# A change to a kernel

A Trainium2 kernel in raw Bass. Each change is traced through the code before it is run; then its result is given, and at the end why.

## The inputs

From the reference program:

~~~python
kernel_name = 'mk_seq_postln_d1_jaxref_r8_41af75'
~~~

The reference program's inputs, by name, type and shape:

~~~text
L0_attn_hidden_states: float32 [8, 512, 128]
L0_attn_W_in: float32 [512, 128]
L0_attn_conv_w: float32 [256, 4]
L0_attn_conv_b: float32 [256]
L0_attn_log_dt: float32 [256]
L0_attn_log_A_real: float32 [256, 8]
L0_attn_A_imag: float32 [256, 8]
L0_attn_C_re: float32 [256, 8]
L0_attn_C_im: float32 [256, 8]
L0_attn_D: float32 [256]
L0_attn_W_out: float32 [128, 256]
L0_ffn_gate_w: float32 [8, 128]
L0_ffn_gate_b: float32 [8]
L0_ffn_expert_bias: float32 [8]
L0_ffn_w1: float32 [8, 128, 512]
L0_ffn_b1: float32 [8, 512]
L0_ffn_w2: float32 [8, 512, 128]
L0_ffn_b2: float32 [8, 128]
~~~

## The kernel

This version passes the check below. Parts that the changes do not touch are left out, as marked.

~~~python
import math
from contextlib import ExitStack
import numpy as np
import concourse.bass as bass
from concourse import mybir
F32 = mybir.dt.float32
I32 = mybir.dt.int32
U32 = mybir.dt.uint32
ALU = mybir.AluOpType
ACT = mybir.ActivationFunctionType
AX = mybir.AxisListType
P = 128
BATCH, SEQ, DM = 8, 512, 128
CHAN, STATES, TAPS = 256, 8, 4
EXPERTS, DFF = 8, 512
TOKENS = BATCH * SEQ
CHUNK = P
CHUNKS = SEQ // CHUNK
TILES = TOKENS // P
PAIRS = TILES // 2
GH = 8
STRIPS, STRIP = 4, 32
PAIR = GH // STRIPS
GROUPS = CHAN // GH
LAGS = CHUNKS - 1
SCOLS = LAGS * BATCH
KLEN = CHUNK + 1
KROW = 2 * CHUNK
BLOCKS = TILES + EXPERTS - 1
# ... lines 30 to 35 left out
KINDS = EXPERTS + 1
MANY = 1000.0
EARLY_QUADS = 5
EARLY_BLOCKS = 12
assert EARLY_BLOCKS <= 4 * EARLY_QUADS - (EXPERTS - 1) and EARLY_BLOCKS % 4 == 0
QUADS = TILES // 4
ROW = DM + 4
TOKEN_COL = DM
NO_TOKEN = 1 << 17
FCH = DFF // P
EPS = 1e-5
MAGIC = float(1.5 * 2 ** 23)
TWO_PI = 6.2831850
QUARTER = float(math.pi / 2)
TURN = float(1.0 / (2.0 * math.pi))
T_SLOTS = 8
LAG_ORDER = (3, 1, 2)
X_BANKS, Z_BANKS = (0, 1, 4, 5), (2, 3, 6, 7)
# ... lines 54 to 59 stand in the diff
    if not isinstance(count, int) or count > 0:
        engine.wait_ge(semaphore, count)
def wait_apart(engine, semaphore, count):
    if not isinstance(count, int) or count > 0:
        engine.wait_ge(semaphore, count)
        engine.nop(nofuse=True)
def build(nc, hidden_t, w_in_t, conv_w, conv_b, states, d_skip, w_out, gate_w_t,
# ... lines 67 to 69 left out
    toeplitz = bass.AP(kext.tensor, 0, [[1, P], [KROW, CHAN], [1, CHUNK]])
# ... lines 71 to 73 left out
    with ctx:
        def sb(name, shape, dt=F32):
            return ctx.enter_context(nc.sbuf_tensor(name, shape, dt))
        def sem(name):
            return ctx.enter_context(nc.semaphore(name))
        banks = ctx.enter_context(nc.psum_tensor("banks", [P, 8 * 512], F32))
        bank = [banks[:, i * 512:(i + 1) * 512] for i in range(8)]
        def backwards(i, at, count):
            return bass.AP(banks[:, :].tensor, i * 512 + at, [[8 * 512, P], [CHUNK, count], [-1, CHUNK]])
        X = sb("X", [P, CHAN, TILES])
        Z = sb("Z", [P, CHAN, TILES])
        BR = sb("BR", [P, 3 * 4096])
        CR = sb("CR", [P, GROUPS * KLEN])
        TR = sb("TR", [P, T_SLOTS * GH * CHUNK])
        RE = sb("RE", [P, 4096 + 3840])
        RW, EN = RE[:, 0:4096], RE[:, 4096:]
# ... lines 90 to 98 left out
        XT = sb("XT", [P, A_BATCH, XPAD + SEQ])
# ... lines 100 to 102 left out
        BC = Wx[:, :, :].rearrange("p t c -> p (t c)").rearrange("p (k m c) -> p k m c", k=2, m=4)
# ... lines 104 to 119 left out
        ident = sb("ident", [P, P])
        LATE = 2048 + 384
        before = Win[:, 2 * GH * SCOLS:]
        ones = EN[:, 2048:2176]
        w_out_d = cbias[:, :]
        centre = sb("centre", [P, DM + EXPERTS])
        Wo = Wx[:, :, :].rearrange("p t c -> p (t c)")[:, 0:2 * (DM + EXPERTS)].rearrange("p (j c) -> p j c", j=2)
        gwT = sb("gwT", [P, EXPERTS])
        gbias = sb("gbias", [P, 3, EXPERTS])
        XG = EN[:, 2816:3328].rearrange("p (k h t) -> p k h t", k=2, h=GH)
        YT = EN[:, 3328:3840].rearrange("p (k c) -> p k c", k=2)
        GT = RW[:, 0:2048].rearrange("p (s k c) -> p s k c", s=2, k=4)
        square = RW[:, 2048:2048 + DM]
# ... lines 133 to 137 left out
        LG = EN[:, 3712:3744].rearrange("p (k e) -> p k e", k=4)
        first = EN[:, 3744:3776].rearrange("p (k e) -> p k e", k=4)
        top = EN[:, 3776:3784].rearrange("p (i k) -> p i k", i=2)
        def late(at, shape, dt=F32):
            view = CR[:, LATE + 768 + at:LATE + 768 + at + shape]
            return view if dt == F32 else view.bitcast(dt)
        pos = late(216, 4 * X1_RING, U32).rearrange("p (s k) -> p s k", s=X1_RING)
# ... lines 145 to 151 stand in the diff
        base = EN[:, 2624:2624 + KINDS]
        bexpf = late(136, BLOCKS + 1)
        bexp = late(176, BLOCKS + 1, I32)
        cnt = late(400, 6 * KINDS).rearrange("p (i e) -> p i e", e=KINDS)
# ... lines 156 to 163 stand in the diff
        B1 = BR[:, 8192:8192 + EXPERTS * FCH]
        B2 = CR[:, 0:1024].rearrange("p (e d) -> p e d", e=EXPERTS)
        rows_home = X[:, :, :].rearrange("p c t -> p (c t)")
        XS = rows_home[:, 0:ROWS_RING * ROW].rearrange("p (s c) -> p s c", s=ROWS_RING)
        F = rows_home[:, 2048:2048 + OUT_RING * DM].rearrange("p (s c) -> p s c", s=OUT_RING)
        stage_home = Z[:, :, :].rearrange("p t c -> p (t c)")
        WS = stage_home[:, 0:STAGE_RING * DFF].rearrange("p (s c) -> p s c", s=STAGE_RING)
        HT = stage_home[:, 2048:2048 + DEEP * DFF].rearrange("p (s c) -> p s c", s=DEEP)
        XsT = stage_home[:, 4096:4096 + DEEP * P].rearrange("p (s c) -> p s c", s=DEEP)
        est = stage_home[:, 4608:4608 + DEEP * 6].rearrange("p (s c) -> p s c", s=DEEP)
        emv = stage_home[:, 4640:4640 + DEEP * 2].rearrange("p (s c) -> p s c", s=DEEP)
        esd = stage_home[:, 4648:4648 + DEEP]
        ers = stage_home[:, 4652:4652 + DEEP]
        x_pairs = X[:, :, :].rearrange("p c (h j b) -> p c h j b", h=2, b=BATCH)
# ... lines 178 to 196 left out
        s_vstep = sem("vector_step")
# ... lines 198 to 239 left out
        s_sq = sem("squares_summed")
        s_sqrt = sem("root_table_loaded")
        s_sd = sem("deviation_ready")
        s_rs = sem("scale_ready")
        s_x1 = sem("x1_ready")
        s_lg = sem("logits_ready")
        s_top = sem("maxima_ready")
        s_empty = sem("empty_rows_ready")
# ... lines 248 to 253 stand in the diff
        s_first = sem("block_rows_ready")
# ... lines 255 to 260 stand in the diff
        s_ext = sem("slots_t_copied")
        s_up = sem("hidden_summed")
        s_ws = [sem(f"first_weights_staged{k}") for k in range(STAGE_RING)]
        s_b1 = sem("first_biases_loaded")
        s_ht = sem("hidden_ready")
        s_dn = sem("expert_out_summed")
        s_f1 = sem("residual_added_to_block")
# ... lines 268 to 277 left out
        def block_of(step, behind):
            n = step - behind
            return n if 0 <= n < BLOCKS else None
        def table_values(engine, which, n, last):
            return nc.values_load_multi_w_load_instructions(
                which[0:1, n:n + 4], engines=[engine.engine], min_val=0, max_val=last,
                skip_runtime_bounds_check_because="the table is counted on the chip and clamped to its range")[1]
# ... lines 285 to 295 left out
        def stage_weights(queue, n, e):
            wait_past(queue, s_up, n - (STAGE_RING - 1))
            queue.dma_start(WS[:, n % STAGE_RING, :], w1.rearrange("e d f -> (e d) f")[bass.ds(e * P, P), :])\
                 .then_inc(s_ws[n % STAGE_RING], 16)
# ... lines 300 to 304 left out
        def _(sp):
            sp.dma_start(prm[:, :, :], states).then_inc(s_params, 16)
            sp.dma_start(cw_row[:, :], conv_w.rearrange("t c -> (t c)").unsqueeze(0)).then_inc(s_cw, 16)
            for b in range(2, A_BATCH):
                load_batch(sp, b)
            sp.dma_start(cbias[:, :], conv_b.to_broadcast([P, CHAN])).then_inc(s_cb, 16)
            sp.dma_start(dskip[:, :], d_skip).then_inc(s_late, 16)
            sp.dma_start(gwT[:, :], gate_w_t).then_inc(s_late, 16)
            sp.dma_start(gbias[:, 0, :], gate_b.to_broadcast([P, EXPERTS])).then_inc(s_late, 16)
            sp.dma_start(gbias[:, 1, :], expert_bias.to_broadcast([P, EXPERTS])).then_inc(s_late, 16)
# ... lines 315 to 326 left out
            for b in range(A_BATCH, BATCH):
# ... lines 328 to 330 left out
                sp.dma_start(rows_of[:, filled:filled + turns, :],
                             empties.unsqueeze(1).to_broadcast([P, turns, FILL_ROWS * ROW])).then_inc(s_fill, 16)
# ... lines 333 to 337 left out
            def load_toeplitz(r, k):
# ... lines 339 to 341 left out
                sp.dma_start(Tring[:, k, :, :], toeplitz[:, bass.ds(group * GH, GH), :]).then_inc(s_t[k], 16)
# ... lines 343 to 350 left out
            sp.dma_start(B1, b1).then_inc(s_b1, 16)
            sp.dma_start(W2.rearrange("p e q -> p (e q)"), w2).then_inc(s_ew, 16)
            sp.dma_start(B2.rearrange("p e d -> p (e d)"), b2.to_broadcast([P, EXPERTS * DM])).then_inc(s_ew, 16)
            for n in range(QUADS - A_BATCH):
                sp.wait_ge(s_o, n * 4 + 4)
                load_batch(sp, n)
            last_row = EMPTY_ROW
            def load_slots(n, row):
                slot, turn = n % ROWS_RING, n // ROWS_RING
                if turn:
                    old = n - ROWS_RING
# ... lines 362 to 367 stand in the diff
            for n in range(EARLY_QUADS):
                sp.wait_ge(s_sc[(n + A_BATCH) % BATCH], 64)
            for n in range(4):
                load_slots(n, rows[n])
            for g in range(4, BLOCKS, 4):
                if g == EARLY_BLOCKS:
                    sp.wait_ge(s_be2, 2)
                    sp.wait_ge(s_first, 2)
                    for n in range(EARLY_QUADS, QUADS):
                        sp.wait_ge(s_sc[(n + A_BATCH) % BATCH], 64)
                rows = table_values(sp, first_row, g, last_row)
                experts = table_values(sp, bexp, g, EXPERTS - 1)
                for k in range(min(4, BLOCKS - g)):
                    load_slots(g + k, rows[k])
                    stage_weights(sp, g + k, experts[k])
            for k in range(OUT_RING):
                sp.wait_ge(s_out[k], 16 * ((BLOCKS - 1 - k) // OUT_RING + 1))
        @block.gpsimd
        def _(pool):
            nc.gpsimd.memset(XT[:, :, 0:XPAD], 0.0).then_inc(s_pad, 1)
            nc.gpsimd.iota(jrow[:, :], [[1, KLEN]], base=0, channel_multiplier=0, allow_small_or_imprecise_dtypes=True)
            nc.gpsimd.iota(tau[:, :], [[CHUNK, LAGS]], base=CHUNK - 1, channel_multiplier=-1,
# ... lines 390 to 396 left out
            nc.gpsimd.affine_select(out=mask16[:, :], in_=mask16[:, :], compare_op=ALU.is_ge, fill=0.0, base=0,
                                    pattern=[[-STRIP // 2, 2], [-STRIP, STRIPS], [-STATES, PAIR]], channel_multiplier=1).then_inc(s_pstep, 1)
            pool.wait_ge(s_pstep, 3)
            nc.gpsimd.affine_select(out=mask16[:, :], in_=mask16[:, :], compare_op=ALU.is_ge, fill=0.0, base=STATES - 1,
                                    pattern=[[STRIP // 2, 2], [STRIP, STRIPS], [STATES, PAIR]], channel_multiplier=-1).then_inc(s_pstep, 1)
            pool.wait_ge(s_pstep, 4)
            nc.gpsimd.tensor_tensor(mask8[:, :], mask16[:, 0:GH], mask16[:, GH:2 * GH], ALU.add).then_inc(s_const, 1)
# ... lines 404 to 409 left out
            nc.gpsimd.affine_select(out=ident[:, :], in_=ident[:, :], compare_op=ALU.is_equal, fill=0.0, base=0,
                                    pattern=[[-1, P]], channel_multiplier=1).then_inc(s_const, 1)
            def group_tables(r, k):
# ... lines 413 to 416 left out
                nc.gpsimd.tensor_tensor(
                    BC[:, k, 0:LAGS, :].rearrange("p m (s r n) -> p (m s) r n", s=STRIPS, r=2),
                    Btab[:, :, :, :, :, one].rearrange("p m s r n g -> p (m s) r (n g)"),
                    falls.unsqueeze(2).to_broadcast([P, LAGS * STRIPS, 2, PAIR * STATES]), ALU.mult).then_inc(s_bc, 1)
            pool.wait_ge(s_c, 2)
            nc.gpsimd.memset(ones, 1.0)
            nc.gpsimd.iota(erow, [[-1, EXPERTS]], base=EXPERTS, channel_multiplier=0, allow_small_or_imprecise_dtypes=True)
            def up_or_down(view, first_up, step_up, first_down, step_down):
                pairs = view.rearrange("p (q r) -> p r q", r=2)
                for r, at, step in ((0, first_up, step_up), (1, first_down, step_down)):
                    nc.gpsimd.iota(pairs[:, r, :], [[step, EXPERTS // 2]], base=at, channel_multiplier=0,
                                   allow_small_or_imprecise_dtypes=True)
            up_or_down(ebase, 0, REGION, 1 - REGION, -REGION)
            up_or_down(free_row, 0, REGION, 1 - REGION, -REGION)
            up_or_down(base[:, 0:EXPERTS], 0, REGION, REGION - P, REGION)
            up_or_down(back[:, 0:EXPERTS], -P, 0, P, 0)
            nc.gpsimd.memset(base[:, EXPERTS:], float(EMPTY_ROW))
            nc.gpsimd.memset(back[:, EXPERTS:], 0.0)
            nc.gpsimd.memset(row_steps[:, :, EXPERTS:], 0.0)
            for r, step in ((0, P), (1, -P)):
                nc.gpsimd.iota(row_steps[:, :, 0:EXPERTS].rearrange("p b (q r) -> p r b q", r=2)[:, r, :, :],
                               [[step, BLOCKS + 1], [0, EXPERTS // 2]], base=0, channel_multiplier=0,
# ... lines 439 to 447 stand in the diff
            for k in range(2):
                group_tables(0, k)
            with pool.Fori(1, GROUPS // 2) as r:
                for k in range(2):
                    group_tables(r, k)
            def dispatch(s):
                at = quad_of(s, 0)
                if at:
                    n, slot, batch = at
                    wait_apart(pool, s_pos, n + 1)
                    wait_apart(pool, s_x1, n + 1)
                    if n == 0:
                        pool.wait_ge(s_rconst, 1)
                        pool.wait_ge(s_fill, 16 * len(FILLS))
                    for k in range(4):
# ... lines 463 to 468 stand in the diff
            nc.gpsimd.iota(x1_tokens[:, :, TOKEN_COL].bitcast(U32), [[P, TILES]], base=0, channel_multiplier=1)\
              .then_inc(s_rconst, 1)
            for s in range(QUADS):
                dispatch(s)
            for n in range(BLOCKS):
                slot = n % OUT_RING
                wait_apart(pool, s_f7, n + 1)
                pool.indirect_dma_start(
                    out_rows, bass.IndirectOffsetOnAxis(XS[:, n % ROWS_RING, TOKEN_COL:TOKEN_COL + 1].bitcast(U32), 0),
                    F[:, slot, :], None, bounds_check=TOKENS - 1, oob_is_err=False).then_inc(s_out[slot], 16)
        @block.scalar
        def _(act):
# ... lines 481 to 490 left out
            def c_decay(groups):
                for g in groups:
                    last = nc.scalar.activation(Ctab[:, g, :], jrow[:, :], ACT.Exp, scale=sm[:, AR, g:g + 1])
                last.then_inc(s_ce, 1)
# ... lines 495 to 499 left out
            def keep_z(i, k):
                n = i * 4 + k
                act.wait_ge(s_a, n + 1)
                nc.scalar.activation(z_pairs[:, :, k % 2, :, bass.ds(i * 2 + k // 2, 1)].rearrange("p c j b -> p j (c b)"),
                                     bank[Z_BANKS[k]][:, :].rearrange("p (j c) -> p j c", j=2), ACT.Copy).then_inc(s_z, 1)
            def state_sines(i):
                for q, scale, bias in ((1, TWO_PI, 0.0), (0, -TWO_PI, quarter[:, :])):
                    rows = Btab[:, LAG_ORDER[i] - 1, :, q, :, :].rearrange("p s n g -> p s (n g)")
                    act.wait_ge(s_bt, i * 2 + 2)
                    nc.scalar.activation(rows, rows, ACT.Sin, scale=scale, bias=bias).then_inc(s_bs, 1)
# ... lines 510 to 515 left out
            def c_turns(half):
                act.wait_ge(s_phi, 1)
                for g in range(half * 16, half * 16 + 16):
                    last = nc.scalar.activation(turnsC[:, g, :], jrow[:, :], ACT.Identity, scale=sm[:, TURNS, g:g + 1],
                                                bias=sm[:, PHI, g:g + 1])
                last.then_inc(s_cl, 1)
# ... lines 522 to 551 left out
            def group_input(r, k):
                g = r * 2 + k
                wait_past(act, s_tm, g - 1)
                nc.scalar.activation(XG[:, k, :, :], X[:, bass.ds(g * GH, GH), :], ACT.Silu).then_inc(s_xg, 1)
            def group_product(r, k):
                g = r * 2 + k
                wait_past(act, s_y, g - 1)
                nc.scalar.activation(BC[:, k, LAGS, :], Ctab[:, bass.ds(g, 1), 1:KLEN].rearrange("p g j -> p (g j)"),
                                     ACT.Copy).then_inc(s_cc, 1)
                act.wait_ge(s_tm, g + 1)
                later_first = backwards(k, CHUNK - 1, 2)
                nc.scalar.activation(YT[:, k, :].rearrange("p (j u) -> p j u", j=2), later_first, ACT.Copy).then_inc(s_yt, 1)
# ... lines 564 to 581 left out
            def copy_gated(s):
                at = quad_of(s, 0)
                if at:
                    n, slot, batch = at
                    wait_past(act, s_o, n * 4 - 4)
                    for j in range(2 if n else 1):
                        act.wait_ge(s_tp, n * 4 + (j * 2 + 2))
                        nc.scalar.activation(GT[:, slot, j * 2:j * 2 + 2, :].rearrange("p k c -> p (k c)"), bank[j],
                                             ACT.Copy).then_inc(s_gt, 1)
            def squares(s):
                at = quad_of(s, 1)
                if at:
                    n, slot, batch = at
                    wait_past(act, s_rs, n - 1)
                    for k in range(4):
                        act.wait_ge(s_o, n * 4 + (k // 2 * 2 + 2))
                        wait_past(act, s_sq, n * 4 + k)
                        nc.scalar.activation(square, projected(slot, k)[:, 0:DM], ACT.Square,
                                             accum_out=ssq[:, slot, k:k + 1]).then_inc(s_sq, 1)
            def deviation(s):
                at = quad_of(s, 1)
                if at:
                    n, slot, batch = at
                    act.wait_ge(s_sq, n * 4 + 4)
                    act.wait_ge(s_sqrt, 1)
                    nc.scalar.activation(sd[:, slot, :], ssq[:, slot, :], ACT.Sqrt, scale=1.0 / DM, bias=epscol[:, :])\
                      .then_inc(s_sd, 1)
            nc.scalar.activation(sd[:, 0, 0:1], epscol[:, :], ACT.Sqrt).then_inc(s_sqrt, 1)
            for s in range(QUADS + 1):
                if s != 1:
                    copy_gated(s)
                squares(s)
                deviation(s)
                if s == 1:
                    copy_gated(s)
            def copy_slots(step):
                n = block_of(step, 0)
# ... lines 619 to 625 stand in the diff
                    part = slice(n // 2 * 2 % DEEP, n % DEEP + 1)
                    act.wait_ge(s_f4, n + 1)
                    nc.scalar.activation(esd[:, part], emv[:, part, 1], ACT.Sqrt, bias=epscol[:, :]).then_inc(s_f5, 1)
            def bias_and_relu(step, experts):
                n = block_of(step, 1)
                if n is not None:
                    slot = n % DEEP
# ... lines 633 to 645 stand in the diff
                expert_deviations(step)
                bias_and_relu(step, experts)
                if step and step % 4 == 0 and step < BLOCKS:
                    if step == EARLY_BLOCKS:
                        act.wait_ge(s_be2, 2)
                    experts = table_values(act, bexp, step, EXPERTS - 1)
        @block.vector
        def _(dve):
            steps = [0]
            def done(instruction):
                steps[0] += 1
                instruction.then_inc(s_vstep, 1)
                dve.wait_ge(s_vstep, steps[0])
            tt = nc.vector.tensor_tensor
            ts = nc.vector.tensor_scalar
            stt = nc.vector.scalar_tensor_tensor
# ... lines 662 to 665 left out
            done(stt(v(AR), v(DT), -1.0, v(EA), ALU.mult, ALU.mult))
            done(stt(v(AI), v(DT), TURN, prm[:, A_IM, :], ALU.mult, ALU.mult))
# ... lines 668 to 671 left out
            tt(smt[:, :, :], smt[:, :, :], sm[:, T1:T1 + 2, :], ALU.subtract).then_inc(s_ang, 1)
            dve.wait_ge(s_win, 16)
            dve.wait_ge(s_cwb, 2)
            for j in range(2):
                tt(Wx[:, j * 2:j * 2 + 2, :], Win[:, 0:CHAN].unsqueeze(1).to_broadcast([P, 2, CHAN]),
                   bank[6 + j][:, :].rearrange("p (t c) -> p t c", t=2), ALU.mult).then_inc(s_wx, 1)
            def bias(i, k):
# ... lines 679 to 681 left out
                tt(x_pairs[:, :, k % 2, :, b].rearrange("p c j b -> p j (c b)"),
                   bank[X_BANKS[k]][:, :].rearrange("p (j c) -> p j c", j=2),
                   cbias[:, :].unsqueeze(1).to_broadcast([P, 2, CHAN]), ALU.add).then_inc(s_xb, 1)
            def state_turns(i, step):
                lag = tau[:, LAG_ORDER[i] - 1:LAG_ORDER[i]]
                for half in range(2):
# ... lines 688 to 690 left out
                    if step:
                        dve.wait_ge(s_bw, i * 6 + ((step - 1) * 2 + half + 1))
                    if step == 0:
                        ts(cosine, row, lag, MAGIC, ALU.mult, ALU.add).then_inc(s_bw, 1)
                    elif step == 1:
                        ts(cosine, cosine, MAGIC, None, ALU.subtract).then_inc(s_bw, 1)
                    elif step == 2:
                        stt(sine, row, lag, cosine, ALU.mult, ALU.subtract).then_inc(s_bw, 1)
                    else:
                        stt(cosine, sine, -1.0, sine, ALU.mult, ALU.max).then_inc(s_bt, 1)
# ... lines 701 to 735 left out
            ts(v(T3), v(T1), 1.0, None, ALU.add).then_inc(s_rat, 1)
# ... lines 737 to 756 left out
            ts(v(PHI), v(PHI), phase[:, :], None, ALU.add).then_inc(s_phi, 1)
# ... lines 758 to 761 left out
            tt(at, v(AMP).rearrange("p (a b) -> p a b", b=4).unsqueeze(3).to_broadcast([P, GROUPS // 4, 4, GH]),
               mask16[:, 0:GH].unsqueeze(1).unsqueeze(1).to_broadcast([P, GROUPS // 4, 4, GH]), ALU.mult).then_inc(s_sel, 1)
            def c_fraction(half):
# ... lines 765 to 768 left out
                tt(part, part, whole, ALU.subtract).then_inc(s_ct, 1)
# ... lines 770 to 811 left out
            tt(Kx[:, :, CHUNK - 1], Kx[:, :, CHUNK - 1], dskip[:, :], ALU.add).then_inc(s_kx, 1)
            for k in range(1, 4):
                bias(3, k)
            def states(r, k):
# ... lines 816 to 818 left out
                shape = [P, STRIPS, PAIR, SCOLS]
# ... lines 820 to 824 left out
            def output(r, k):
# ... lines 826 to 830 left out
                tt(group, bank[4 + k][:, 0:GH * TILES], gates, ALU.mult).then_inc(s_yc, 1)
# ... lines 832 to 834 left out
            ts(centre[:, 0:DM], ident[:, :], 1.0 / DM, None, ALU.subtract).then_inc(s_ctr, 1)
            tt(gbias[:, 2, :], gbias[:, 0, :], gbias[:, 1, :], ALU.add).then_inc(s_ctr, 1)
# ... lines 837 to 845 left out
            nc.vector.tensor_copy(centre[:, DM:], bank[2][:, 0:EXPERTS]).then_inc(s_gw, 1)
            output(GROUPS // 2 - 1, 1)
            dve.wait_ge(s_wop, 1)
            nc.vector.tensor_copy(Wo.rearrange("p j c -> p (j c)"), bank[3][:, 0:2 * (DM + EXPERTS)])\
              .then_inc(s_wox, 1)
            def scale(s):
                at = quad_of(s, 1)
                if at:
                    n, slot, batch = at
                    dve.wait_ge(s_sd, n + 1)
# ... lines 856 to 861 stand in the diff
                    n, slot, batch = at
                    dve.wait_ge(s_o, n * 4 + 4)
                    dve.wait_ge(s_rs, n + 1)
                    tt(LG.rearrange("p (b k) e -> p b k e", b=2), all_projected(slot, DM, EXPERTS),
                       rs[:, slot, :].rearrange("p (b k) -> p b k", b=2).unsqueeze(3).to_broadcast([P, 2, 2, EXPERTS]),
                       ALU.mult).then_inc(s_lg, 1)
                    dve.wait_ge(s_lg, n * 2 + 1)
                    tt(LG, LG, gbias[:, 2, :].unsqueeze(1).to_broadcast([P, 4, EXPERTS]), ALU.add).then_inc(s_lg, 1)
                    dve.wait_ge(s_lg, n * 2 + 2)
                    nc.vector.tensor_reduce(top[:, 0, :], LG, AX.X, ALU.max).then_inc(s_top, 1)
                    dve.wait_ge(s_top, n * 4 + 1)
                    tt(first, LG, each_expert(top[:, 0, :]), ALU.is_equal).then_inc(s_top, 1)
                    dve.wait_ge(s_top, n * 4 + 2)
                    tt(first, first, erow.unsqueeze(1).to_broadcast([P, 4, EXPERTS]), ALU.mult).then_inc(s_top, 1)
# ... lines 876 to 882 stand in the diff
                    n, slot, batch = at
                    tt(X1[:, batch, :, 0:DM].rearrange("p (b k) c -> p b k c", b=2), all_projected(slot, 0, DM),
                       rs[:, slot, :].rearrange("p (b k) -> p b k", b=2).unsqueeze(3).to_broadcast([P, 2, 2, DM]),
                       ALU.mult).then_inc(s_x1, 1)
            def places(s):
                at = quad_of(s, 2)
# ... lines 889 to 964 stand in the diff
                dve.wait_ge(s_f5, n // 2 + 1)
                nc.vector.reciprocal(ers[:, part], esd[:, part]).then_inc(s_f6, 1)
            def second_bias(n, e):
                slot = n % OUT_RING
                dve.wait_ge(s_f1, n + 1)
                tt(F[:, slot, :], F[:, slot, :], B2[:, bass.ds(e, 1), :].rearrange("p e d -> p (e d)"), ALU.add)\
                  .then_inc(s_f2, 1)
            def normalize(n):
                slot, deep = n % OUT_RING, n % DEEP
                dve.wait_ge(s_f6, n // 2 + 1)
                ts(F[:, slot, :], F[:, slot, :], emv[:, deep, 0:1], ers[:, deep:deep + 1], ALU.subtract, ALU.mult)\
                  .then_inc(s_f7, 1)
            def moments(n):
                slot, deep = n % OUT_RING, n % DEEP
                dve.wait_ge(s_f2, n + 1)
                nc.vector.bn_stats(est[:, deep, :], F[:, slot, :]).then_inc(s_f3, 1)
                wait_apart(dve, s_f3, n + 1)
                nc.vector.bn_aggr(emv[:, deep, :], est[:, deep, :]).then_inc(s_f4, 1)
            experts = table_values(dve, bexp, 0, EXPERTS - 1)
            for new in range(BLOCKS + 2):
                if new < BLOCKS:
                    residual(new)
                if new >= 2 and new % 2 == 0:
                    scales_of(new - 2)
                if new < BLOCKS:
                    second_bias(new, experts[new % 4])
                if new >= 2:
# ... lines 992 to 998 stand in the diff
            mm = nc.tensor.matmul
            def project(i, k):
                n = i * 4 + k
                batch = i * 2 + k // 2
                slot = batch % A_BATCH
                pe.wait_ge(s_xt[slot], (batch // A_BATCH + 1) * 16)
# ... lines 1005 to 1008 left out
                for j in range(2):
                    chunk = k % 2 * 2 + j
                    for tap in range(TAPS):
                        at = chunk * CHUNK + tap
                        mm(bank[X_BANKS[k]][:, j * CHAN:(j + 1) * CHAN], XT[:, slot, at:at + CHUNK], Wx[:, tap, :],
                           start=(tap == 0), stop=(tap == TAPS - 1))
                    at = XPAD + chunk * CHUNK
                    last = mm(bank[Z_BANKS[k]][:, j * CHAN:(j + 1) * CHAN], XT[:, slot, at:at + CHUNK], Win[:, CHAN:],
                              start=True, stop=True)
                last.then_inc(s_a, 1)
            pe.wait_ge(s_one, 1)
            pe.wait_ge(s_cw, 16)
            for j in range(2):
                mm(bank[6 + j][:, :], one_row[:, :], cw_row[:, j * 512:j * 512 + 512], start=True, stop=True).then_inc(s_cwb, 1)
# ... lines 1023 to 1030 left out
            for q in range(4):
                for strip in range(4):
                    for half in range(2):
                        g = half * 16 + strip * 4 + q
                        last = mm(bank[4 + half][strip * 32:strip * 32 + 32, 0:CHUNK], Sel[:, g, :], Ctab[:, g, 0:CHUNK],
                                  start=(q == 0), stop=(q == 3))
            last.then_inc(s_kp, 1)
            for i, k in steps[13:]:
                project(i, k)
            def mix(r, k):
# ... lines 1041 to 1047 left out
                for lag in range(LAGS):
                    cols = SCOLS - lag * BATCH
                    for strip in range(STRIPS):
                        at = slice(strip * STRIP, (strip + 1) * STRIP)
                        last = mm(out_s[at, :, lag * BATCH:], BC[:, k % 2, lag, at],
                                  xg[:, strip * PAIR:(strip + 1) * PAIR, 0:cols], start=(lag == 0), stop=(lag == LAGS - 1))
                last.then_inc(s_s, 1)
                pe.wait_ge(s_t[k], (r + 1) * 16)
                wait_past(pe, s_yt, g - 1)
                for h in range(GH):
                    at, part = h // 4 * P, h % 4 * TILES
                    last = mm(yt[part:part + TILES, at:at + P], xg[:, h, :], Tring[:, k, h, :], start=True, stop=True)
                last.then_inc(s_tm, 1)
# ... lines 1061 to 1085 left out
            mm(bank[2][:, 0:EXPERTS], centre[:, 0:DM], gwT[:, :], start=True, stop=True).then_inc(s_gwp, 1)
# ... lines 1087 to 1089 left out
            for j in range(2):
                last = mm(bank[3][:, j * (DM + EXPERTS):(j + 1) * (DM + EXPERTS)], w_out_d[:, j * P:j * P + P], centre[:, :],
                          start=True, stop=True)
            last.then_inc(s_wop, 1)
            pe.wait_ge(s_yc, GROUPS)
            def transpose_gated(s):
                at = quad_of(s, 0)
                if at:
                    n, slot, batch = at
                    for k in range(4):
                        wait_past(pe, s_gt, n * 2 + (k // 2 - 1))
                        for j in range(2):
                            at = (k % 2) * 256 + j * P
                            last = nc.tensor.transpose(bank[k // 2][:, at:at + P], X[:, j * P:j * P + P, batch + k * BATCH],
                                                       ident[:, :])
                        last.then_inc(s_tp, 1)
            def output_projection(s):
                at = quad_of(s, 1)
                if at:
                    n, slot, batch = at
                    wait_past(pe, s_x1, n - 1)
                    wait_past(pe, s_sq, (n - 1) * 4)
                    pe.wait_ge(s_wox, 1)
                    pe.wait_ge(s_xt[batch % A_BATCH], 32 + 16 * (batch < A_BATCH))
                    for k in range(4):
                        pe.wait_ge(s_gt, n * 2 + (k // 2 + 1 if n else 2))
                        at = XPAD + k * CHUNK
                        mm(projected(slot, k), XT[:, batch % A_BATCH, at:at + CHUNK], centre[:, :], start=True, stop=False)
                        for j in range(2):
                            last = mm(projected(slot, k), GT[:, slot, k, j * P:j * P + P], Wo[:, j, :], start=False,
                                      stop=(j == 1))
                        last.then_inc(s_o, 1)
            def count(s):
                at = quad_of(s, 2)
# ... lines 1124 to 1156 stand in the diff
                    stage = n % STAGE_RING
                    pe.wait_ge(s_ws[stage], (n // STAGE_RING + 1) * 16)
# ... lines 1159 to 1165 stand in the diff
                n = block_of(step, 3)
                if n is not None:
                    pe.wait_ge(s_ht, n + 1)
# ... lines 1169 to 1180 stand in the diff
                    if step - 3 == EARLY_BLOCKS:
                        pe.wait_ge(s_be2, 2)
                    experts = table_values(pe, bexp, step - 3, EXPERTS - 1)
                down(step, experts)
_ORDER = ("hidden_t", "w_in_t", "conv_w", "conv_b", "states", "d_skip",
          "w_out", "gate_w_t", "gate_b", "expert_bias", "w1", "b1", "w2", "b2")
def kernel(**inputs):
# ... lines 1188 to 1192 left out
    def by_group(x):
        return x.reshape((GH, GROUPS) + x.shape[1:]).swapaxes(0, 1).reshape(x.shape)
# ... lines 1195 to 1222 left out
        args.append(nc.dram_tensor(name, x.shape, _mybir.dt.from_np(x.dtype), kind="ExternalInput").ap())
# ... lines 1224 to 1227 left out
~~~

## The check

Each version is built for the chip and then run in the instruction-level simulator with its race detector on. The run must end, and the outputs must be finite and agree with the reference within bounds. A version can fail by a data race, a semaphore race, a deadlock, NaN or inf, wrong values, a read of memory that it has not written, or a refusal by the build. The simulator fills memory that was never written with NaN and refuses most reads of bytes that still belong to an earlier tile. The race detector takes semaphore waits and drains, with what follows from them, as order. Queue order serves between TensorE's matmuls and transposes, except in the row-tile case below; on another engine it does not order a compute instruction's write after an earlier compute instruction's read, whatever the distance. It also counts as data races, when nothing orders them, two engines on one PSUM bank and 32-partition quadrant, reads included; two matmuls from different row tiles of one tiling mode into one bank and quadrant; and two Pool instructions in which different Q7 cores both read or both write the same 16 partitions, the cores being counted from each operand's start partition. A wait on an engine's compute instruction covers its earlier compute instructions. Most reads of SBUF or PSUM bytes last written under another tensor's name are refused, padding included.

## Change 1, to the kernel above

~~~diff
--- before.py
+++ after.py
@@ -54,6 +54,8 @@
 A_BATCH = 4
 XPAD = TAPS - 1
 EARLY = 14
+UP_BANKS, SLOT_BANKS, DOWN_BANKS = (0, 1, 4, 5), (2, 3), (6, 7)
+AHEAD = 2
 ROWS_RING, OUT_RING, STAGE_RING, DEEP = 12, 8, 4, 4
 X1_RING = 8
 def wait_past(engine, semaphore, count):
@@ -145,7 +147,6 @@
         posf = late(44, 4)
         ebase = EN[:, 2176:2184]
         free_row = EN[:, 2184:2192]
-        total = late(72, EXPERTS)
         brow = EN[:, 2200:2200 + BLOCKS + 1]
         row_steps = EN[:, 2240:2240 + (BLOCKS + 1) * KINDS].rearrange("p (b e) -> p b e", e=KINDS)
         back = EN[:, 2608:2608 + KINDS]
@@ -156,8 +157,11 @@
         erow = EN[:, 2192:2200]
         bstart = late(264, BLOCKS + 1)
         first_row = late(304, BLOCKS + 1, I32)
-        OH = EN[:, 0:64].rearrange("p (s k e) -> p s k e", s=2, e=EXPERTS)
-        place = EN[:, 64:96].rearrange("p (k e) -> p k e", e=EXPERTS)
+        OH = EN[:, 0:80].rearrange("p (s e k) -> p s e k", s=2, e=EXPERTS)
+        upto = EN[:, 80:160].rearrange("p (s c) -> p s c", s=2)
+        carry = EN[:, 192:232]
+        full_from = EN[:, 232:248].rearrange("p (i e) -> p i e", i=2)
+        place = EN[:, 160:192].rearrange("p (k e) -> p k e", e=EXPERTS)
         passed, begun, block_rows = [EN[:, at:at + (BLOCKS + 1) * KINDS].rearrange("p (b e) -> p b e", e=KINDS)
                                      for at in (768, 1152, 1536)]
         W2 = BR[:, 4096:8192].rearrange("p (e q) -> p e q", e=EXPERTS)
@@ -248,6 +252,7 @@
         s_fill = sem("slots_emptied")
         s_pl = sem("places_step")
         s_oh = sem("one_hot_ready")
+        s_upto = sem("one_hot_summed")
         s_cp = sem("counts_ready")
         s_pos = sem("positions_ready")
         s_be2 = sem("block_experts_ready")
@@ -255,6 +260,7 @@
         s_sc = [sem(f"rows_dispatched{k}") for k in range(X1_RING)]
         s_rconst = sem("dispatch_constants_ready")
         s_cconst = sem("counting_constants_ready")
+        s_oc = sem("one_hot_constants_ready")
         s_ew = sem("expert_weights_loaded")
         s_xs = [sem(f"slots_loaded{k}") for k in range(ROWS_RING)]
         s_ep = sem("slots_transposed")
@@ -362,6 +368,9 @@
                     sp.wait_ge(s_out[old % OUT_RING], (old // OUT_RING + 1) * 16)
                 sp.dma_start(XS[:, slot, :], slots_dram[bass.ds(row, P), :]).then_inc(s_xs[slot], 16)
             sp.wait_ge(s_be2, 1)
+            experts = table_values(sp, bexp, 0, EXPERTS - 1)
+            for n in range(STAGE_RING):
+                stage_weights(sp, n, experts[n])
             sp.wait_ge(s_first, 1)
             rows = table_values(sp, first_row, 0, last_row)
             sp.wait_ge(s_tp, QUADS * 4)
@@ -439,9 +448,9 @@
                                allow_small_or_imprecise_dtypes=True)
             nc.gpsimd.iota(brow, [[1, BLOCKS + 1]], base=0, channel_multiplier=0, allow_small_or_imprecise_dtypes=True)
             pool.wait_ge(s_a, PAIRS)
-            nc.gpsimd.memset(before, 1.0).then_inc(s_cconst, 1)
+            nc.gpsimd.memset(before, 0.0).then_inc(s_cconst, 1)
             pool.wait_ge(s_cconst, 1)
-            nc.gpsimd.affine_select(out=before, in_=before, compare_op=ALU.is_gt, fill=0.0, base=0, pattern=[[1, P]],
+            nc.gpsimd.affine_select(out=before, in_=before, compare_op=ALU.is_gt, fill=-1.0, base=0, pattern=[[1, P]],
                                     channel_multiplier=-1).then_inc(s_cconst, 1)
             pool.wait_ge(s_bs, LAGS * 2)
             pool.wait_ge(s_be, LAGS)
@@ -463,6 +472,10 @@
                         pool.indirect_dma_start(slots_dram, bass.IndirectOffsetOnAxis(pos[:, batch, k:k + 1], 0),
                                                 X1[:, batch, k, :], None).then_inc(s_sc[batch], 16)
             pool.wait_ge(s_yc, GROUPS)
+            nc.gpsimd.memset(OH[:, :, :, 4], 0.0)
+            nc.gpsimd.memset(carry, 1.0).then_inc(s_oc, 1)
+            pool.wait_ge(s_oc, 1)
+            nc.gpsimd.memset(carry.rearrange("p (e k) -> p e k", e=EXPERTS)[:, :, 0], 0.0).then_inc(s_oc, 1)
             nc.gpsimd.memset(cnt[:, 5, EXPERTS:], 0.0)
             nc.gpsimd.memset(cnt[:, 1, EXPERTS:], MANY)
             nc.gpsimd.memset(x1_tokens[:, :, TOKEN_COL + 1:], 0.0)
@@ -619,7 +632,7 @@
                 if n is not None:
                     act.wait_ge(s_ep, n + 1)
                     wait_past(act, s_up, n - (DEEP - 1))
-                    nc.scalar.activation(XsT[:, n % DEEP, :], bank[4 + n % 2][:, 0:P], ACT.Copy).then_inc(s_ext, 1)
+                    nc.scalar.activation(XsT[:, n % DEEP, :], bank[SLOT_BANKS[n % 2]][:, 0:P], ACT.Copy).then_inc(s_ext, 1)
             def expert_deviations(step):
                 n = block_of(step, 5)
                 if n is not None and (n % 2 or n == BLOCKS - 1):
@@ -633,13 +646,11 @@
                     act.wait_ge(s_up, n + 1)
                     wait_past(act, s_dn, n - (DEEP - 1))
                     for c in range(FCH):
-                        last = nc.scalar.activation(HT[:, slot, c * P:c * P + P], bank[n % 4][:, c * P:c * P + P], ACT.Relu,
-                                                    bias=B1[:, bass.ds(experts[n % 4] * FCH + c, 1)])
+                        last = nc.scalar.activation(HT[:, slot, c * P:c * P + P], bank[UP_BANKS[n % 4]][:, c * P:c * P + P],
+                                                    ACT.Relu, bias=B1[:, bass.ds(experts[n % 4] * FCH + c, 1)])
                     last.then_inc(s_ht, 1)
             act.wait_ge(s_be2, 1)
             experts = table_values(act, bexp, 0, EXPERTS - 1)
-            for n in range(STAGE_RING):
-                stage_weights(act, n, experts[n])
             act.wait_ge(s_b1, 16)
             for step in range(BLOCKS + 5):
                 copy_slots(step)
@@ -856,6 +867,8 @@
                     nc.vector.reciprocal(rs[:, slot, :], sd[:, slot, :]).then_inc(s_rs, 1)
             def each_expert(a):
                 return a.unsqueeze(2).to_broadcast([P, 4, EXPERTS])
+            def hot(slot):
+                return OH[:, slot, :, 0:4].rearrange("p e k -> p k e")
             def choose(s):
                 at = quad_of(s, 1)
                 if at:
@@ -876,7 +889,10 @@
                     dve.wait_ge(s_top, n * 4 + 3)
                     nc.vector.tensor_reduce(top[:, 1, :], first, AX.X, ALU.max).then_inc(s_top, 1)
                     dve.wait_ge(s_top, n * 4 + 4)
-                    tt(OH[:, slot, :, :], first, each_expert(top[:, 1, :]), ALU.is_equal).then_inc(s_oh, 1)
+                    tt(hot(slot), first, each_expert(top[:, 1, :]), ALU.is_equal).then_inc(s_oh, 1)
+                    dve.wait_ge(s_oh, n + 1)
+                    nc.vector.tensor_tensor_scan(upto[:, slot, :], carry, OH[:, slot, :, :].rearrange("p e k -> p (e k)"), 0.0,
+                                                 ALU.mult, ALU.add).then_inc(s_upto, 1)
             def normalize_quad(s):
                 at = quad_of(s, 1)
                 if at:
@@ -889,76 +905,79 @@
                 if at:
                     n, slot, batch = at
                     dve.wait_ge(s_cp, n + 1)
-                    wait_past(dve, s_pl, n * 5)
-                    counted = bank[6 + slot][:, 0:32].rearrange("p (k e) -> p k e", k=4)
-                    tt(place, counted, free_row.unsqueeze(1).to_broadcast([P, 4, EXPERTS]), ALU.add).then_inc(s_pl, 1)
-                    nc.vector.tensor_reduce(total, bank[6 + slot][:, 32:64].rearrange("p (k e) -> p e k", k=4), AX.X, ALU.add)\
-                      .then_inc(s_pl, 1)
-                    dve.wait_ge(s_pl, n * 5 + 2)
-                    tt(place, place, OH[:, slot, :, :], ALU.mult).then_inc(s_pl, 1)
-                    tt(free_row, free_row, total, ALU.add).then_inc(s_pl, 1)
-                    dve.wait_ge(s_pl, n * 5 + 4)
+                    wait_past(dve, s_pl, n * 4)
+                    counted = bank[6 + slot][:, 0:40].rearrange("p (e k) -> p k e", e=EXPERTS)
+                    tt(place, counted[:, 0:4, :], free_row.unsqueeze(1).to_broadcast([P, 4, EXPERTS]), ALU.add).then_inc(s_pl, 1)
+                    dve.wait_ge(s_pl, n * 4 + 1)
+                    tt(place, place, hot(slot), ALU.mult).then_inc(s_pl, 1)
+                    tt(free_row, free_row, counted[:, 4, :], ALU.add).then_inc(s_pl, 1)
+                    dve.wait_ge(s_pl, n * 4 + 3)
                     nc.vector.tensor_reduce(posf, place, AX.X, ALU.add).then_inc(s_pl, 1)
-                    dve.wait_ge(s_pl, n * 5 + 5)
+                    dve.wait_ge(s_pl, n * 4 + 4)
                     stt(pos[:, batch, :], posf, -1.0, posf, ALU.mult, ALU.max).then_inc(s_pos, 1)
-            def block_table(quads, at, end):
-                c = lambda i: cnt[:, i, :]
-                blocks, taken = c(1)[:, 0:EXPERTS], c(5)[:, 0:EXPERTS]
+            c = lambda i: cnt[:, i, :]
+            blocks, taken = c(1)[:, 0:EXPERTS], c(5)[:, 0:EXPERTS]
+            def kinds_of(at, end):
                 count = end - at
                 shape = [P, count, KINDS]
-                each_kind = lambda a: a.unsqueeze(1).to_broadcast(shape)
-                each_block = brow[:, 0:count].unsqueeze(2).to_broadcast(shape)
-                over, under, rows = passed[:, 0:count, :], begun[:, 0:count, :], block_rows[:, 0:count, :]
-                spare_rows = P - 1.0 if at else 0.0
-                dve.wait_ge(s_pl, quads * 5)
-                done(tt(c(0)[:, 0:EXPERTS], free_row, ebase, ALU.subtract))
-                done(ts(blocks, c(0)[:, 0:EXPERTS], 1.0 / P, spare_rows / P - 0.5 + 0.5 / P, ALU.mult, ALU.add))
+                return (count, lambda a: a.unsqueeze(1).to_broadcast(shape), brow[:, 0:count].unsqueeze(2).to_broadcast(shape),
+                        passed[:, 0:count, :], begun[:, 0:count, :], block_rows[:, 0:count, :])
+            def blocks_by_expert(quads, at):
+                if at:
+                    done(ts(taken, c(3)[:, 0:EXPERTS], -1.0, float(EARLY_BLOCKS), ALU.mult, ALU.add))
+                    done(stt(taken, taken, 0.0, blocks, ALU.max, ALU.min))
+                dve.wait_ge(s_pl, quads * 4)
+                done(stt(blocks, free_row, 1.0 / P, full_from[:, 1 if at else 0, :], ALU.mult, ALU.subtract))
                 done(ts(blocks, blocks, MAGIC, MAGIC, ALU.add, ALU.subtract))
                 if at:
                     done(tt(blocks, blocks, taken, ALU.subtract))
-                dve.wait_ge(s_rconst, 1)
                 done(nc.vector.tensor_tensor_scan(c(2), ones[:, 0:1].to_broadcast([P, KINDS]), c(1), 0.0, ALU.mult, ALU.add))
+            def experts_of_blocks(at, end):
+                count, each_kind, each_block, over, under, rows = kinds_of(at, end)
                 tt(c(3), c(2), c(1), ALU.subtract)
                 done(tt(over, each_kind(c(2)), each_block, ALU.is_le))
                 done(nc.vector.tensor_reduce(bexpf[:, 0:count], over, AX.X, ALU.add))
                 tt(under, each_kind(c(3)), each_block, ALU.is_le)
-                done(ts(bexpf[:, 0:count], bexpf[:, 0:count], EXPERTS - 1.0, None, ALU.min))
-                nc.vector.tensor_copy(bexp[:, at:end], bexpf[:, 0:count]).then_inc(s_be2, 1)
-                if at:
-                    tt(c(4), c(3), c(5), ALU.subtract)
-                    done(tt(under, under, over, ALU.subtract))
-                    done(tt(c(4), c(4), back, ALU.mult))
-                else:
-                    tt(c(4), c(3), back, ALU.mult)
-                    done(tt(under, under, over, ALU.subtract))
+                ts(bexp[:, at:end], bexpf[:, 0:count], EXPERTS - 1.0, None, ALU.min).then_inc(s_be2, 1)
+                if at:
+                    done(tt(c(4), c(3), c(5), ALU.subtract))
+            def rows_of_kinds(at, end):
+                count, each_kind, each_block, over, under, rows = kinds_of(at, end)
+                tt(c(4), c(4) if at else c(3), back, ALU.mult)
+                done(tt(under, under, over, ALU.subtract))
                 done(tt(c(4), c(4), base, ALU.add))
+            def rows_of_blocks(at, end):
+                count, each_kind, each_block, over, under, rows = kinds_of(at, end)
                 done(tt(rows, row_steps[:, 0:count, :], each_kind(c(4)), ALU.add))
                 done(tt(rows, rows, under, ALU.mult))
                 done(nc.vector.tensor_reduce(bstart[:, 0:count], rows, AX.X, ALU.add))
                 nc.vector.tensor_copy(first_row[:, at:end], bstart[:, 0:count]).then_inc(s_first, 1)
-                if not at:
-                    done(ts(taken, c(3)[:, 0:EXPERTS], -1.0, float(EARLY_BLOCKS), ALU.mult, ALU.add))
-                    done(stt(taken, taken, 0.0, blocks, ALU.max, ALU.min))
                 dve.wait_ge(s_first, 2 if at else 1)
             dve.wait_ge(s_yc, GROUPS)
             dve.wait_ge(s_cconst, 2)
+            dve.wait_ge(s_oc, 2)
+            dve.wait_ge(s_rconst, 1)
+            ts(full_from[:, 0, :], ebase, 1.0 / P, 0.5 - 0.5 / P, ALU.mult, ALU.add)
+            done(ts(full_from[:, 1, :], ebase, 1.0 / P, 0.5 - 0.5 / P - (P - 1.0) / P, ALU.mult, ALU.add))
             dve.wait_ge(s_tp, 4)
             nc.vector.tensor_copy(GT[:, 0, 2:4, :].rearrange("p k c -> p (k c)"), bank[1]).then_inc(s_gt, 1)
             for s in range(QUADS + 2):
                 places(s)
                 if s - 1 == EARLY_QUADS:
-                    block_table(EARLY_QUADS, 0, EARLY_BLOCKS)
+                    blocks_by_expert(EARLY_QUADS, 0)
+                    experts_of_blocks(0, EARLY_BLOCKS)
+                    rows_of_kinds(0, EARLY_BLOCKS)
+                    rows_of_blocks(0, EARLY_BLOCKS)
                 scale(s)
                 choose(s)
                 normalize_quad(s)
-            block_table(QUADS, EARLY_BLOCKS, BLOCKS + 1)
             dve.wait_ge(s_ew, 32)
             dve.wait_ge(s_be2, 1)
             def residual(n):
                 slot = n % OUT_RING
                 dve.wait_ge(s_dn, n + 1)
                 wait_past(dve, s_out[slot], n // OUT_RING * 16)
-                tt(F[:, slot, :], bank[6 + n % 2][:, 0:P], XS[:, n % ROWS_RING, 0:DM], ALU.add).then_inc(s_f1, 1)
+                tt(F[:, slot, :], bank[DOWN_BANKS[n % 2]][:, 0:P], XS[:, n % ROWS_RING, 0:DM], ALU.add).then_inc(s_f1, 1)
             def scales_of(n):
                 last = min(n + 1, BLOCKS - 1)
                 part = slice(n % DEEP, last % DEEP + 1)
@@ -992,7 +1011,17 @@
                     normalize(new - 2)
                 if new < BLOCKS:
                     moments(new)
+                    if new == 0:
+                        blocks_by_expert(QUADS, EARLY_BLOCKS)
+                    elif new == 1:
+                        experts_of_blocks(EARLY_BLOCKS, BLOCKS + 1)
+                    elif new == 2:
+                        rows_of_kinds(EARLY_BLOCKS, BLOCKS + 1)
+                    elif new == 3:
+                        rows_of_blocks(EARLY_BLOCKS, BLOCKS + 1)
                     if new % 4 == 3 and new + 1 < BLOCKS:
+                        if new + 1 == EARLY_BLOCKS:
+                            dve.wait_ge(s_be2, 2)
                         experts = table_values(dve, bexp, new + 1, EXPERTS - 1)
         @block.tensor
         def _(pe):
@@ -1124,33 +1153,29 @@
                 if at:
                     n, slot, batch = at
                     pe.wait_ge(s_oh, n + 1)
-                    wait_past(pe, s_pl, (n - 1) * 5)
-                    flat = lambda a: a.rearrange("p k e -> p (k e)")
-                    hot = OH[:, slot, :, :]
-                    counted = bank[6 + slot]
-                    mm(counted[:, 0:32], before[:, :], flat(hot), start=True, stop=False)
-                    for m in range(1, 4):
-                        mm(counted[:, m * EXPERTS:32], ones[:, :], flat(hot[:, 0:4 - m, :]), start=False, stop=(m == 3))
-                    mm(counted[:, 32:64], ones[:, :], flat(hot), start=True, stop=True).then_inc(s_cp, 1)
+                    pe.wait_ge(s_oc, 2)
+                    wait_past(pe, s_pl, (n - 1) * 4)
+                    counted = bank[6 + slot][:, 0:40]
+                    mm(counted, before[:, :], OH[:, slot, :, :].rearrange("p e k -> p (e k)"), start=True, stop=False)
+                    pe.wait_ge(s_upto, n + 1)
+                    mm(counted, ones[:, :], upto[:, slot, :], start=False, stop=True).then_inc(s_cp, 1)
             pe.wait_ge(s_cconst, 2)
-            for s in range(QUADS + 2):
+            for s in range(QUADS + 1):
                 if s != 1:
                     transpose_gated(s)
+                if s == 2:
+                    count(s)
                 output_projection(s)
                 if s == 1:
                     transpose_gated(s)
-                count(s)
-            pe.wait_ge(s_ew, 32)
-            pe.wait_ge(s_sq, QUADS * 4)
-            pe.wait_ge(s_x1, QUADS)
-            pe.wait_ge(s_pl, QUADS * 5)
-            pe.wait_ge(s_be2, 1)
+                if s != 2:
+                    count(s)
             def transpose_slots(step):
                 n = block_of(step, 0)
                 if n is not None:
                     pe.wait_ge(s_xs[n % ROWS_RING], (n // ROWS_RING + 1) * 16)
                     wait_past(pe, s_ext, n - 1)
-                    nc.tensor.transpose(bank[4 + n % 2][:, 0:P], XS[:, n % ROWS_RING, 0:DM], ident[:, :]).then_inc(s_ep, 1)
+                    nc.tensor.transpose(bank[SLOT_BANKS[n % 2]][:, 0:P], XS[:, n % ROWS_RING, 0:DM], ident[:, :]).then_inc(s_ep, 1)
             def up(step):
                 n = block_of(step, 1)
                 if n is not None:
@@ -1159,7 +1184,7 @@
                     pe.wait_ge(s_ext, n + 1)
                     wait_past(pe, s_ht, n - 3)
                     for c in range(FCH):
-                        last = mm(bank[n % 4][:, c * P:c * P + P], WS[:, stage, c * P:c * P + P], XsT[:, n % DEEP, :],
+                        last = mm(bank[UP_BANKS[n % 4]][:, c * P:c * P + P], WS[:, stage, c * P:c * P + P], XsT[:, n % DEEP, :],
                                   start=True, stop=True)
                     last.then_inc(s_up, 1)
             def down(step, experts):
@@ -1169,12 +1194,24 @@
                     wait_past(pe, s_f1, n - 1)
                     e = bass.ds(experts[n % 4], 1)
                     for c in range(FCH):
-                        last = mm(bank[6 + n % 2][:, 0:P], HT[:, n % DEEP, c * P:c * P + P],
+                        last = mm(bank[DOWN_BANKS[n % 2]][:, 0:P], HT[:, n % DEEP, c * P:c * P + P],
                                   W2[:, e, c * DM:(c + 1) * DM].rearrange("p e d -> p (e d)"),
                                   start=(c == 0), stop=(c == FCH - 1))
                     last.then_inc(s_dn, 1)
+            pe.wait_ge(s_sq, (QUADS - 1) * 4)
+            pe.wait_ge(s_x1, QUADS - 1)
+            for step in range(AHEAD):
+                transpose_slots(step)
+                up(step)
+            count(QUADS + 1)
+            pe.wait_ge(s_ew, 32)
+            pe.wait_ge(s_be2, 1)
+            pe.wait_ge(s_sq, QUADS * 4)
+            pe.wait_ge(s_x1, QUADS)
             experts = ()
-            for step in range(BLOCKS + 3):
+            for step in range(AHEAD, BLOCKS + 3):
+                if step == 3:
+                    pe.wait_ge(s_pl, QUADS * 4)
                 transpose_slots(step)
                 up(step)
                 if step % 4 == 3 and step - 3 < BLOCKS:
~~~

### Trace

1. Diff in order.
- Bank tables: `UP_BANKS` (0,1,4,5), `SLOT_BANKS` (2,3), `DOWN_BANKS` (6,7), `AHEAD = 2`.
- `total` goes. `OH` becomes EN 0:80 as (s e k) with k=5. `upto` is 80:160, `place` 160:192, `carry` 192:232, `full_from` 232:248.
- New semaphores `s_upto` and `s_oc`.
- SP stages the first four expert weights, which act did before.
- `before` becomes 0 / -1.
- Pool initialises `OH[..., 4]` and `carry`.
- act reads the new banks.
- DVE: scan into `upto`; four `s_pl` steps per quad, not five; `block_table` is split into four functions, the late half running inside block trips 0 to 3.
- PE: a two-matmul count, `count(2)` moved, two block steps placed before `count(QUADS+1)`.

2. Does the count still give the exclusive rank? `compare_op=ALU.is_gt, fill=-1.0` leaves before[p,j] = 0 for j>p and -1 for p>=j. The first matmul gives -sum over p>=j of OH[p,e,k]. The scan has carry 0 at k=0 and 1 elsewhere, so upto[e,k] is the running sum within one expert. `ones` sums it over the partitions. For k=0..3 the result is the earlier tiles plus the partitions below j. For k=4, OH is zero and the result is the total. `free_row` adds `counted[:, 4, :]`, which is that total. The values are right.

3. Who writes the new bytes? `OH[:, :, :, 4]` and `carry` come from Pool. The second `s_oc` increment follows a wait on the first, and DVE and PE both wait `s_oc` 2. `hot(slot)` is [P,4,8] and matches `first`. Rewriting OH or upto of slot 0 for quad 2 happens at s=3, after `places(3)` waited `s_cp` 2, so PE has finished quad 0. Lines 133 to 137 are left out, so any other view in EN 96:248 cannot be checked.

4. Shape and legality: 40 fp32 columns fit one bank. Each DVE add has one PSUM input. `counted[:, 0:4, :]` is [P,4,8]. The scan operands are [P,40]. The int32 output of `ts(bexp...)` lies in SBUF. All are allowed.

5. `s_pl` arithmetic. Quad 0 waits 1, 3, 4; quad 7 waits 28, 29, 31, 32. PE's `wait_past(pe, s_pl, (n - 1) * 4)` for n=7 is 24, meaning quads 0 to 5 are done, and bank 7 last held quad 5. `posf` and `place` are rewritten only after waits on later DVE instructions.

6. Is the block rounding unchanged? The old form was (free-ebase)/128 + spare/128 - 127/256. The new form is free/128 minus (ebase/128 + 127/256 - spare/128). Every term is a multiple of 1/256 and small, so it is exact. `taken` is computed from the old c(3) and blocks before either is overwritten, as before.

7. Could the early PE steps deadlock? Step 0 needs `s_xs[0]`: SP waits `s_be2` 1, `s_first` 1, `s_tp` 32 and the scatters of quads 0 to 4. None of these needs `count(9)`. Step 1 `up` n=0 needs `s_ws[0]`, issued by SP earlier, and `s_ext` 1 from act, which is past its quad loop by then. `count(9)` needs `s_oh` 8 and `s_upto` 8, made at DVE s=8 before `places(9)`. At PE s=2, `count(2)` needs DVE choose(1), fed by `s_o` 4 and act deviation(1), both earlier. SP's g=12 needs `s_first` 2, made in trip 3, which asks for `s_dn` 4 and hence blocks up to 6. There is no cycle.

8. Banks for the early steps. Slots 0 and 1 write banks 2 and 3 after `s_sq` 28 and `s_x1` 7, which covers quad 6's readers. Up block 0 writes bank 0, whose act copy was awaited through `s_gt` 16. Block 1 (bank 1) and block 2 (bank 4) follow `s_sq` 32 and `s_x1` 8. `down` for block 0 writes bank 6 after `s_pl` 32. `projected` is left out; its layout is taken as two banks per slot, 2/3 then 4/5.

9. SP staging writes Z 0:2048 after `s_be2` 1. DVE reached that after `s_yc` GROUPS, so the gate readers are finished. The first four stages have no earlier reader in the ring.

10. The split table, early call (at=0), DVE order: `tt(c(3)...)`; `done(tt(over...))`; `done(reduce bexpf)`; then `tt(under, each_kind(c(3)), each_block, ALU.is_le)` with no increment; then `ts(bexp[:, at:end]...).then_inc(s_be2, 1)` with no DVE wait. `if at:` is false, so its `done` is skipped. Next, in `rows_of_kinds`, comes `tt(c(4), c(3), back, ALU.mult)` with no wait, then `done(tt(under, under, over, ALU.subtract))`.

11. Which wait lies between the write of `under` (EN 1152, 12 x 9 = 108 elements) and its read and rewrite? The removed `done(ts(bexpf..., ALU.min))` used to supply it. Now the last DVE wait precedes the first `tt(under...)`, and the next one is attached after the second. The Trainium skill's VectorE page says the DRAIN does not make a same-engine read-after-write safe, though it measured that one intervening op removes the stale read. Here two ops intervene, so the values probably come out right. The check, however, takes waits and drains as order and, among compute instructions, credits queue order only between TensorE's matmuls and transposes, except in the row-tile case. The pair is a read-after-write plus a write-after-write on the same bytes with neither.

12. The late call: `done(tt(c(4), c(3), c(5), ...))` follows `tt(under...)`, and its wait covers it. Only the early call is open. The `bexpf` and c(3) rewrites in trip 1 come after several `done` waits.

13. Weighing: arithmetic, semaphores, banks and progress all close on the printed lines. The one access without a closing line is `under` in the early table, on every schedule. The forecast is a data race on VectorE between the `is_le` write of `begun` and the subtract that reads and overwrites it. The remaining doubt is whether the detector treats a distance of two Vector instructions as order for a read after a write.

Verdict before the run: it fails with a data race (chance of passing: 37 in 100).

### Result

The version failed with a data race.

~~~text
RaceCondition: Single-core race (core 0)
READ(RE) without proper synchronization with prior op WRITE(RE) which is DVE instruction #264, but this READ is only synchronized with DVE instructions through #263.
Prior Instruction I-3721 : DVE TensorTensor wait:S[vector_step]>=62 out=[dt.float32@RE_set+5248:[[7936, 128], [1, 108]]] in=[dt.float32@CR_set+3627:[[4128, 128], [0, 12], [1, 9]], dt.float32@RE_set+6296:[[7936, 128], [1, 12], [0, 9]]] op=AluOpType.is_le 
Current Instruction I-3724 : DVE TensorTensor out=[dt.float32@RE_set+5248:[[7936, 128], [1, 108]]] in=[dt.float32@RE_set+5248:[[7936, 128], [1, 108]], dt.float32@RE_set+4864:[[7936, 128], [1, 108]]] op=AluOpType.subtract  update:S[vector_step]++1
~~~

## Trying a fix

Steps 10 and 11 found it. I-3721 is the early `is_le` into `under` (`RE_set+5248` = 4096 + 1152, 108 elements), DVE instruction #264; I-3724 is the subtract, ordered only through #263. The repair issues `tt(under, ...)` before the `bexpf` reduction, whose existing `done` then covers both writes.

~~~diff
--- before.py
+++ after.py
@@ -937,6 +937,6 @@
                 tt(c(3), c(2), c(1), ALU.subtract)
                 done(tt(over, each_kind(c(2)), each_block, ALU.is_le))
+                tt(under, each_kind(c(3)), each_block, ALU.is_le)
                 done(nc.vector.tensor_reduce(bexpf[:, 0:count], over, AX.X, ALU.add))
-                tt(under, each_kind(c(3)), each_block, ALU.is_le)
                 ts(bexp[:, at:end], bexpf[:, 0:count], EXPERTS - 1.0, None, ALU.min).then_inc(s_be2, 1)
                 if at:
~~~

The wait after `over` already covers the write of c(3), so `under` may read it at once. The wait on the later reduction then covers `under` in both table calls, before `rows_of_kinds` subtracts. No operand, count or semaphore total changes. The remaining risk is a second fault hidden behind this one, in the early block steps on the left-out `projected` banks or in the reused EN columns. Chance of passing: 85 in 100.

The patched version passed the check.

The pass confirms that nothing else in the change fails this check on the inputs run; the patched version was not run on a chip. The patch cures the fault without a new wait: the `done` of the `bexpf` reduction now also orders `under`. It changes only the order: the `bexpf` reduction now stands behind `under`, which the `bexp` write with its `s_be2` increment did already. The printed table code shows no other place to mend.

## Why change 1 failed

The deciding rule is the check's: on DVE only waits and drains give order. In the kernel before the change, `done(ts(bexpf[:, 0:count], ...))` stood between the write and the subtract, and a wait on an engine's compute instruction covers its earlier compute instructions. For the chip, the VectorE page's trials make harm unlikely with two instructions between, though they used other operands and the page adds that AWS's compiler wants a semaphore. This pair was not run on a chip.

The trace in hindsight. The forecast was right. Steps 10 and 11 decided it, and they hold: they name the write, the read, the two instructions between (`ts(bexp...)` and the `c(4)` multiply), the missing wait and the removed `done`. Recounted: 12 × 9 = 108, `s_pl` 28, 29, 31, 32 for quad 7, `s_sq` 28 and `s_x1` 7 before the early steps.

Step 8 assumed the layout of `projected`, which stands in left-out lines, and step 3 left other EN views open. So step 13 was wrong to say that everything but `under` closes on the printed lines. The result settles the doubt of step 13: two Vector instructions of distance are no order for the detector. The pass of the patched version answers, for the simulator and the inputs run, the arithmetic, bank and deadlock questions of steps 2 to 9. The late call of step 12 rests on the printed code, because the patch moves the `under` line there too, ahead of the reduce's `done`.

To carry over. When a change drops or merges a waited Vector instruction, list the earlier reads and writes that its wait also covered, and look for another wait or drain that covers each one before the next access that conflicts with it, be that a read after a write or a write after either, separately for every branch such as `if at:`.
